# A change to a kernel

A Trainium2 kernel in raw Bass. Each change is traced through the code before it is run; then its result is given, and at the end why.

## The inputs

From the reference program:

~~~python
kernel_name = 'mk_sandwich_d1_jaxref_r4_343e3b'
_drawn_inputs = setup_inputs
def setup_inputs(seed: int=0):
    np.random.seed(seed)
    _w = jnp.asarray
    def _L0_attn_setup():
        import jax, jax.numpy as jnp
        import numpy as np
        H = 16
        G = 4
        THETA = 10000.0
        def _rope(x, cos, sin):
            x0 = x[..., ::2]
            x1 = x[..., 1::2]
            r0 = x0 * cos - x1 * sin
            r1 = x0 * sin + x1 * cos
            return jnp.stack([r0, r1], axis=-1).reshape(x.shape)
        key = jax.random.key(seed)
        ks = jax.random.split(key, 5)
        B, S, D = (2, 512, 256)
        return {'x': jax.random.normal(ks[0], (B, S, D), jnp.float32), 'Wq': jax.random.normal(ks[1], (D, D), jnp.float32) * 0.02, 'Wk': jax.random.normal(ks[2], (D, D // G), jnp.float32) * 0.02, 'Wv': jax.random.normal(ks[3], (D, D // G), jnp.float32) * 0.02, 'Wo': jax.random.normal(ks[4], (D, D), jnp.float32) * 0.02}
    _L0_attn_in = _L0_attn_setup()
    def _L0_ffn_setup():
        import jax, jax.numpy as jnp
        import numpy as np
        THRESH_FACTOR = 0.7
        def ternary_quantize(w):
            delta = THRESH_FACTOR * jnp.mean(jnp.abs(w))
            return jnp.where(w > delta, 1.0, jnp.where(w < -delta, -1.0, 0.0)).astype(w.dtype)
        key = jax.random.key(seed)
        k1, k2, k3 = jax.random.split(key, 3)
        B, S, D_IN, D_OUT = (8, 1024, 256, 256)
        inp = {'input': jax.random.normal(k1, (B, S, D_IN), dtype=jnp.float32), 'weight': jax.random.normal(k2, (D_OUT, D_IN), dtype=jnp.float32) * (1.0 / np.sqrt(D_IN)), 'alpha': jnp.ones((1,), dtype=jnp.float32), 'bias': jax.random.normal(k3, (D_OUT,), dtype=jnp.float32) * (1.0 / np.sqrt(D_IN))}
        return inp
    _L0_ffn_in = _L0_ffn_setup()
    _d = {'L0_attn_x': _L0_attn_in['x'], 'L0_attn_Wq': _L0_attn_in['Wq'], 'L0_attn_Wk': _L0_attn_in['Wk'], 'L0_attn_Wv': _L0_attn_in['Wv'], 'L0_attn_Wo': _L0_attn_in['Wo'], 'L0_ffn_weight': _L0_ffn_in['weight'], 'L0_ffn_alpha': _L0_ffn_in['alpha'], 'L0_ffn_bias': _L0_ffn_in['bias']}
    _x0 = _d['L0_attn_x']
    _d['L0_attn_x'] = jax.random.normal(jax.random.fold_in(jax.random.key(seed), 1), (8, 1024, 256), dtype=_x0.dtype)
    del _x0
    return _d
def setup_inputs(seed=0):
    import zlib
    import numpy as np
    out = dict(_drawn_inputs(seed))
    spreads = {}
    factors = {'L0_attn_Wq': 3.738, 'L0_attn_Wk': 3.697, 'L0_ffn_bias': 8.0}
    for name, (base, spread) in spreads.items():
        noise = np.random.default_rng([zlib.crc32(name.encode()), seed]).standard_normal(out[name].shape)
        drawn = base * np.exp(spread * noise) if base else spread * noise
        out[name] = jnp.asarray(drawn.astype(out[name].dtype))
    for name, factor in factors.items():
        out[name] = (out[name] * factor).astype(out[name].dtype)
    return out
~~~

## The kernel

This version passes the check below. Parts that the changes do not touch are left out, as marked.

~~~python
import concourse.bass as bass
from concourse import mybir
from contextlib import ExitStack
F32 = mybir.dt.float32
F16 = mybir.dt.float16
I32 = mybir.dt.int32
ALU = mybir.AluOpType
ACT = mybir.ActivationFunctionType
AX = mybir.AxisListType
P = 128
B, S, D = 8, 1024, 256
H, HKV = 16, 4
G = H // HKV
HD = D // H
NPAIR = HD // 2
HALF = S // 2
KT = S // P
ST = HALF // P
DT = D // P
# ... lines 20 to 28 left out
MROWS = 2
# ... lines 30 to 38 left out
LAG = 2
STEPS = HKV * KT
# ... lines 41 to 45 left out
VCOLS = 2 * HD
# ... lines 47 to 56 left out
EPI = {8: [("WO", 0, 1)], 9: [("WO", 1, 1)], 10: [("WO", 2, 1)], 11: [("WO", 3, 1)],
       20: [("HT", 0)], 22: [("HT", 1)], 25: [("FF", 0, 2)], 27: [("FF", 2, 2)]}
EPI_ALONE = {8: [("WO", 0, 1)], 9: [("WO", 1, 1)], 10: [("WO", 2, 1)], 11: [("WO", 3, 1)],
# ... lines 60 to 62 left out
A_MOM, Y_MOM, F_MOM = (9, 10, 11, 11), (15, 15, 16, 16), (27, 27, 30, 30)
INVERT, SPREAD, SCALED = {22: 0, 4: -1}, {22: 0, 4: -1}, {27: 0, 7: -1}
X_NORM_FIRST, X_NORM, A_NORM, Y_NORM, F_NORM = 8, 18, 12, 17, 31
ACT_SPLIT, BIAS = {21: 0, 23: 1}, {26: (0, 1), 28: (2, 3)}
# ... lines 67 to 91 left out
class Half:
    def __init__(self, b, qc, scores=True, maxima=STEPS, turned=range(1, HKV + 1), pro=None, pro1=None,
                 epi=None, late=None, rot=None, base=0, first=0, steps=STEPS, load_x=None, mom=None, flush=True):
        self.b, self.qc = b, qc
        self.scores = scores
        self.maxima = maxima
        self.turned = turned
        self.pro = pro
        self.pro1 = pro1
        self.epi = epi
        self.base = base
        self.first = first
        self.steps = range(first, steps)
# ... lines 105 to 107 left out
        self.mom = mom
        self.early = pro is not None and mom is not None
        self.x_mom = X_MOM_FIRST if self.early else X_MOM
        self.x_norm = X_NORM_FIRST if self.early else X_NORM
        self.x_load = X_LOAD_FIRST if self.early else X_LOAD
        self.x_split = X_SPLIT_FIRST if self.early else X_SPLIT
# ... lines 114 to 119 stand in the diff
        n = 0
        for s in self.steps:
            for i, j in enumerate(JORDER):
                if scores:
# ... lines 124 to 129 left out
    def turns(self, s):
        return s % KT == TURN and s // KT + 1 in self.turned
    def jobs(self, s):
        out = [("MT", s // KT)] if self.turns(s) else []
        if self.pro is not None:
            out += (PRO_ALONE if self.alone else PRO_EARLY if self.early else PRO).get(s, [])
# ... lines 136 to 142 stand in the diff
    def values_at(self, s):
        kinds = [job[0] for job in self.jobs_behind(s, 1)]
        if kinds and "XT" not in kinds and "HT" not in kinds:
            return {3: ALL}
        return {1: (0, 1), 3: (1, 2)}
    def jobs_behind(self, s, i):
        if i == 1 and self.scores:
            return [job for job in self.jobs(s) if job[0] != "MT"]
        if i == 3:
            return [job for job in self.jobs(s) if job[0] == "MT" or not self.scores]
# ... lines 153 to 157 left out
def sandwich_kernel(nc, x, wq, wk, wv, wo, wf, alpha, bias, rope_q, rope_k, out):
    ctx = ExitStack()
    with ctx:
        def sb(name, shape, dt):
            return ctx.enter_context(nc.sbuf_tensor(name, shape, dt))
        def sem(name):
            return ctx.enter_context(nc.semaphore(name))
# ... lines 165 to 184 left out
        heads = sb("heads", [P, 2, HALF], F32)
        pairs = sb("pairs", [P, DT, HALF], F32)
# ... lines 187 to 190 left out
        attnT = sb("attnT", [P, DT, HALF], F32)
# ... lines 192 to 195 left out
        wq_in = sb("wq_in", [P, DT, D], F32)
# ... lines 197 to 213 left out
        ident = sb("ident", [P, P], F32)
# ... lines 215 to 219 left out
        m_half = sb("m_half", [P, KT], F32)
        def stats(name, n):
            return (sb(f"{name}_bn", [P, n, 6], F32), sb(f"{name}_mv", [P, n, 2], F32),
                    sb(f"{name}_nm", [P, n], F32), sb(f"{name}_ve", [P, n], F32),
                    sb(f"{name}_rs", [P, n], F32), sem(f"{name}_joined"))
        st_x, st_a, st_y, st_f = stats("sx", KT), stats("sa", ST), stats("sy", ST), stats("sf", ST)
# ... lines 226 to 231 stand in the diff
        consts = sem("consts")
        w_cols = sem("w_cols")
        w_high = sem("w_high")
        w_parted = sem("w_parted")
# ... lines 236 to 246 left out
        x_first = [sem(f"x_first{n}") for n in range(KT // XT_TILES)]
        res_loaded = sem("res_loaded")
        ring_full = sem("ring_full")
        ring_read = sem("ring_read")
        max_full = sem("max_full")
        max_read = sem("max_read")
        max_split = sem("max_split")
        max_loaded = sem("max_loaded")
        pv_step = sem("pv_step")
        heads_read = sem("heads_read")
        heads_moved = sem("heads_moved")
# ... lines 258 to 263 stand in the diff
        y_mom = sem("y_mom")
        f_mom = sem("f_mom")
        x_norm = sem("x_norm")
        a_norm = sem("a_norm")
        y_added = sem("y_added")
        y_norm = sem("y_norm")
# ... lines 270 to 283 left out
        divided = sem("divided")
        last_added = sem("last_added")
        stored = sem("stored")
        def schedule(half, eng, prepare=None):
# ... lines 288 to 299 left out
            for b in range(B - 2):
                h = Half(b, 1, pro1=b + 1, epi=(b, 0), late=(b - 1, 1) if b > 0 else None, rot=(b + 1, 0),
                         base=at, mom=b + 2)
                half(h)
                at += h.count
                h = Half(b + 1, 0, pro=b + 2, epi=(b, 1), late=(b, 0), rot=(b + 1, 1),
                         base=at, load_x=b + 3 if b + 3 < B else None)
# ... lines 307 to 319 left out
        def at_least(eng, s, value):
            if not isinstance(value, int) or value > 0:
                eng.wait_ge(s, value)
        def root(eng, st, n, norm):
            eng.tensor_tensor(st[4][:, :], st[3][:, :], m_half[:, 0:n], ALU.pow).then_inc(norm, 1)
        def join(eng, st, n, mom, nth):
            bn, mv, nm, ve, _, joined = st
            at = nth * JOIN_OPS
            eng.wait_ge(mom, (nth + 1) * n)
# ... lines 329 to 332 left out
            eng.tensor_scalar(nm[:, :], mv[:, :, 0], -0.5, None, ALU.mult).then_inc(joined, 1)
            eng.tensor_scalar(ve[:, :], ve[:, :], 1.0 / D, EPS, ALU.mult, ALU.add).then_inc(joined, 1)
            eng.tensor_scalar(mv[:, :, 1], mv[:, :, 1], 0.5, None, ALU.mult).then_inc(joined, 1)
            eng.wait_ge(joined, at + 6)
            eng.tensor_tensor(mv[:, :, 1], mv[:, :, 1], mv[:, :, 1], ALU.mult).then_inc(joined, 1)
# ... lines 338 to 340 left out
        def normalise(eng, dst, src, st, n, norm, nth, per):
            _, _, nm, _, rs, _ = st
            eng.wait_ge(norm, RAISED + nth * per + 1)
# ... lines 344 to 372 left out
        def rotate_q(eng, h, row, a):
# ... lines 374 to 381 left out
            eng.tensor_tensor(rot_mul[:, 3, :], odd, cs[:, 0, :], ALU.mult).then_inc(rot_step, 1)
# ... lines 383 to 404 left out
        def split_x(eng, h, n):
# ... lines 406 to 410 left out
            eng.wait_ge(ring_full, h.base)
# ... lines 412 to 414 left out
        def split_weights(eng):
# ... lines 416 to 421 left out
            for src, dst in ((q, wq_parts), (k, wk_parts)):
                eng.tensor_tensor(dst[:, 1, :, :, :].rearrange("p t e n -> p (t e n)"), src,
                                  dst[:, 0, :, :, :].rearrange("p t e n -> p (t e n)"), ALU.subtract).then_inc(w_parted, 1)
        def norm_attention(eng, nth):
            normalise(eng, act, act, st_a, ST, a_norm, nth, ST + 1)
            eng.wait_ge(res_loaded, (nth + 1) * 16)
            for t in range(ST):
                eng.wait_ge(a_norm, RAISED + nth * (ST + 1) + 2 + t)
                eng.tensor_tensor(res[:, t, :], res[:, t, :], act[:, t, :], ALU.add).then_inc(y_added, 1)
        def split_act(eng, h, nth, dt):
            eng.wait_ge(ring_read, h.done("HT", dt))
            eng.tensor_copy(act_parts[:, 0, dt, :], actT[:, dt, :]).then_inc(act_part, 1)
            eng.wait_ge(act_part, nth * DT + dt + 1)
            eng.tensor_tensor(act_parts[:, 1, dt, :], actT[:, dt, :], act_parts[:, 0, dt, :], ALU.subtract)\
               .then_inc(act_split, 1)
        def add_bias(eng, h, tiles):
            for t in tiles:
                eng.wait_ge(ring_read, h.done("FF", t, 1) if h.alone else h.done("FF", t // 2 * 2, 2))
                eng.tensor_tensor(act[:, t, :], act[:, t, :], bias_sb[:, :], ALU.add).then_inc(biased, 1)
# ... lines 441 to 449 left out
        def scale_heads(eng, h, pair):
            eng.wait_ge(inv_spread, (h.pair0 + pair + 1) * 16)
            if pair < 0:
                eng.wait_ge(ring_full, h.base)
            elif h.epi is not None:
                eng.wait_ge(ring_full, h.done("WO", ST - 1, 1))
            eng.tensor_tensor(attnT[:, pair % DT, :], pairs[:, pair % DT, :], inv_rows[:, pair % DT, :], ALU.mult)\
               .then_inc(divided, 1)
        def roots(eng, h, s):
            if h.mom is not None and s == h.x_norm:
                join(eng, st_x, KT, x_mom, h.mom)
# ... lines 461 to 467 stand in the diff
                            eng.wait_ge(mom, (nth + 2) * ST + 2)
                        else:
# ... lines 470 to 476 stand in the diff
            if h.pro is not None:
                if s in h.x_split:
                    for n in h.x_split[s]:
                        split_x(eng, h, n)
            if h.rot is not None and s == Q_ROT:
                rotate_q(eng, h, *h.rot)
                split_q(eng, *h.rot)
            if h.pro1 is not None and s == 1 - LEAD:
                rotate_q(eng, h, h.pro1, 1)
                split_q(eng, h.pro1, 1)
# ... lines 487 to 500 stand in the diff
            if h.epi is not None:
                if s == F_NORM:
                    norm_forward(eng, h, nth)
        block = ctx.enter_context(nc.Block())
        @block.sync
        def _(eng):
# ... lines 507 to 511 left out
            for dst, src in ((wk_in, wk), (wq_in, wq)):
# ... lines 513 to 547 left out
            def swap_k(h):
                eng.wait_ge(ring_read, h.done("K", 1) if h.alone else h.done("K"))
# ... lines 550 to 565 left out
            def move_heads(h, g):
                eng.wait_ge(heads_read, h.group0 + g + 1)
# ... lines 568 to 571 left out
                eng.dma_start(sums[r:r + P // 2, g // 2 % 2, :], heads[1:P:VCOLS, g % 2, :])\
                   .then_inc(heads_moved, 16)
                eng.dma_start(pairs[r:r + P // 2, g // 2 % 2, :], heads[0:P:2, g % 2, :])\
                   .then_inc(heads_moved, 16)
            def store_inverses(h, pair):
                eng.wait_ge(inverted, h.pair0 + pair + 1)
                eng.dma_start(inv_dram[pair % DT, :, :].rearrange("j (k n) -> (j k) n", n=FOLD),
                              inv_sums[:, pair % DT, :]).then_inc(inv_stored, 16)
            def spread_inverses(h, pair):
                at_least(eng, divided, h.pair0 + pair)
                eng.wait_ge(inv_stored, (h.pair0 + pair + 1) * 16)
                eng.dma_start(inv_rows[:, pair % DT, :],
                              inv_dram[pair % DT, :, :].unsqueeze(1).broadcast_to([2 * G, HD, HALF]))\
                   .then_inc(inv_spread, 16)
            def half(h):
                if h.load_x is not None and h.pro is None:
                    eng.wait_ge(ring_full, h.base)
                    load_x(h.load_x)
                if h.scores or h.flush:
                    eng.wait_ge(ring_full, h.base)
# ... lines 592 to 598 stand in the diff
                        eng.wait_ge(f_norm, RAISED + (lb * 2 + lq + 1) * (ST + 2))
                        eng.dma_start(out[lb, lq * HALF:(lq + 1) * HALF, :].rearrange("(t p) d -> p t d", p=P),
                                      res[:, :, :]).then_inc(stored, 16)
                    if h.epi is not None and s == RES_LOAD:
                        load_res(*h.epi)
# ... lines 604 to 610 stand in the diff
                    if h.rot is not None and s == Q_STAGE:
                        stage_q(*h.rot)
                    if h.rot is not None and s == Q_LOAD:
                        load_q(*h.rot)
                    if h.turns(s):
                        nxt = h.qc * HKV + s // KT + 1
                        qc, g = nxt // HKV % 2, nxt % HKV
                        eng.wait_ge(ring_read, h.done("MT", s // KT))
                        for side in range(2):
# ... lines 620 to 626 stand in the diff
                        take_k(h.b + 1, s // KT - 1)
                    if h.pro is not None and s == K_SWAP:
                        swap_k(h)
                    if h.pro is not None and s == K_STAGE:
                        stage_k(h.pro)
                    if h.epi is not None and s == STEPS - 1 and h.alone:
                        eb, eq = h.epi
# ... lines 634 to 637 left out
                if h.alone and h.pro is not None:
# ... lines 639 to 648 left out
        def _(eng):
            for s in (x_norm, a_norm, y_norm, f_norm):
                eng.sem_inc(s, RAISED)
            eng.memset(ident[:, :], 0.0).then_inc(consts, 1)
            eng.memset(ident_h[:, :], 0.0).then_inc(consts, 1)
            eng.wait_ge(consts, 2)
            for m in (ident, ident_h):
                eng.affine_select(out=m[:, :], in_=m[:, :], compare_op=ALU.not_equal, fill=1.0, base=0,
# ... lines 657 to 661 left out
            eng.wait_ge(consts, CONSTS)
            def take_v(h, b, g):
                eng.tensor_copy(v_cols[:, g, :, :].rearrange("p k (c v) -> p k c v", v=2)[:, :, :, 0], v_next[:, :, g * HD:(g + 1) * HD])\
# ... lines 665 to 670 stand in the diff
                    if h.scores and h.qc == 1 and s in V_TAKEN and h.b is not LAST:
                        eng.wait_ge(ring_read, h.done("V", 3))
                        for g in V_TAKEN[s]:
                            eng.wait_ge(pv_step, (h.group0 + g + 1) * KT)
                            take_v(h, h.b + 1, g)
                    if h.alone and h.pro is not None and s == Q_ROT_FIRST:
# ... lines 677 to 681 left out
                    if h.alone and h.pro is not None and s == h.x_norm:
# ... lines 683 to 690 left out
        def _(eng):
# ... lines 692 to 711 left out
            def move(dst, src, unit=1.0):
                eng.activation(dst, src, ACT.Copy, scale=unit).then_inc(ring_read, 1)
            def columns(part):
                return (part[0] * HALF // 2, (part[0] + 1) * HALF // 2) if part else (0, HALF)
            def half(h):
                n = 0
                for s in h.steps:
                    if h.alone and h.pro is not None and s == 24:
                        stage_first_q()
# ... lines 721 to 726 stand in the diff
                        if i == 2 and (s + LEAD) % KT == 0 and h.first < s <= h.maxima:
                            high_max(h, (s + LEAD) // KT - 1)
                        if h.scores:
                            eng.wait_ge(ring_full, h.done("ST", s, j))
                            eng.activation(probs[:, s % PSLOTS, j, :], ring[:, (h.base + n) % RING, :], ACT.Exp,
# ... lines 732 to 734 left out
            def high_max(h, g):
                nth, par = h.group0 + g, g % 2
                eng.wait_ge(max_read, (nth + 1) * G * ST)
                if h.scores:
                    eng.wait_ge(ring_full, h.done("MT", g - 3) if g >= 3 else h.base)
                rows = row_max[:, par, :].rearrange("p (r n) -> p r n", r=2)
                eng.activation(max_parts[:, par, :, 0, :], rows, ACT.Copy, scale=1.0 / ROW_UNIT).then_inc(max_split, 1)
            def copy_jobs(h, jobs, n):
                for job in jobs:
                    kind, a = job[0], job[1:]
                    src = ring[:, (h.base + n) % RING, :]
                    eng.wait_ge(ring_full, h.done(*job))
# ... lines 747 to 753 left out
                    elif kind == "K":
                        if h.pro > 0:
                            eng.wait_ge(rot_step, rot_at(h.pro - 1, "K") + 2)
# ... lines 757 to 769 left out
                    elif kind == "HT":
                        eng.activation(actT[:, a[0], :], src, ACT.Copy, scale=ACT_UNIT).then_inc(ring_read, 1)
                    elif kind == "WO":
                        eng.wait_ge(f_norm, RAISED + (h.epi[0] * 2 + h.epi[1]) * (ST + 2))
# ... lines 774 to 780 left out
            def read_heads(h, g):
                nth = h.group0 + g
                eng.wait_ge(pv_step, (nth + 1) * KT)
                at_least(eng, heads_moved, (nth - 1) * 32)
                eng.activation(heads[:, g % 2, :], pv[:, :], ACT.Copy).then_inc(heads_read, 1)
            schedule(half, eng, prepare)
        @block.tensor
        def _(eng):
            eng.wait_ge(consts, CONSTS_FIRST)
            def warm(n):
                for _ in range(n):
                    eng.matmul(smax[:, 0, 0, 0:P], ident[:, :], ident[:, :], start=True, stop=True)
# ... lines 793 to 796 left out
            for dt in range(DT):
                mm = eng.matmul(smax[:, 1, 1, 0:HKV * HD], ones[:, :], wf_neg[:, dt, 0:HKV * HD],
                                start=(dt == 0), stop=(dt == DT - 1))
            mm.then_inc(summed, 1)
# ... lines 801 to 804 left out
            def maxima(h, g, part, side, c):
# ... lines 806 to 819 left out
                mm = eng.matmul(smax[:, side, c, :],
                                q_rows[at:to, qc, kv * KVP + jp, qt * P:(qt + 1) * P],
                                k_rows[at:to, kv, c * 512:(c + 1) * 512], start=True, stop=True)
                if c == 1:
                    mm.then_inc(max_full, 1)
            def values(h, s, first, last):
                step = h.group0 * KT + s
                g, kt = s // KT % HKV, s % KT
                if first == 0:
# ... lines 829 to 832 left out
                    if s >= 0:
                        eng.wait_ge(ring_read, h.done("ST", s, G - 1))
                    else:
                        eng.wait_ge(ring_read, h.base)
                cols = slice(first * HALF // 2, last * HALF // 2)
                for j in range(G):
                    mm = eng.matmul(pv[j * VCOLS:(j + 1) * VCOLS, cols], v_cols[:, g, kt, :],
                                    probs[:, s % PSLOTS, j, cols], start=(kt == 0 and first == 0),
                                    stop=(kt == KT - 1), skip_group_check=True)
                if last == 2:
                    mm.then_inc(pv_step, 1)
            def half(h):
                n = 0
                for s in h.steps:
# ... lines 847 to 853 stand in the diff
                            maxima(h, mg, mkt, 1 - i // 2, i % 2)
                        if h.scores:
                            if i == 0 and kt == 0:
                                eng.wait_ge(max_loaded, (h.group0 + g + 1) * 32)
                            at_least(eng, ring_read, h.ring_free(n))
                            at, to = j % 2 * SIDE, j % 2 * SIDE + SROWS
                            eng.matmul(ring[:, (h.base + n) % RING, :],
                                       k_rows[at:to, g, kt * P:(kt + 1) * P],
                                       q_rows[at:to, h.qc, g * KVP + j // 2, :], start=True, stop=True)\
                               .then_inc(ring_full, 1)
                            n += 1
                        if i == 1:
                            n = projections(h, h.jobs_behind(s, i), n)
                        if i in parts:
# ... lines 868 to 873 stand in the diff
                    dst = ring[:, (h.base + n) % RING, :]
                    at_least(eng, ring_read, h.ring_free(n))
                    if kind == "MT":
                        nth = h.group0 + a[0] + 1
                        par = (a[0] + 1) % 2
                        eng.wait_ge(max_split, (nth + 1) * 2)
                        mm = eng.transpose(dst[0:MROWS * G * ST, 0:P // 2].bitcast(F16),
                                           max_parts[:, par, :, :, :].rearrange("p r m n -> p (r m n)"),
                                           ident_h[:, :])
                    elif kind == "XT":
                        eng.wait_ge(x_norm, RAISED + (h.pro + 1) * (KT + 1))
                        for t in range(ST):
                            mm = eng.transpose(dst[:, t * P:(t + 1) * P],
                                               x_in[:, a[1] * ST + t, a[0] * P:(a[0] + 1) * P],
                                               ident[:, :])
                    elif kind == "K":
                        if h.alone:
                            eng.wait_ge(w_cols, 6 * DT)
                        if h.alone and a[0] == 0:
                            eng.wait_ge(abs_done, 1)
                            eng.matmul(smax[:, 0, 1, 0:1], ones[:, :], abs_sum[:, :], start=True, stop=True).then_inc(w_prep, 1)
# ... lines 895 to 898 left out
                        else:
                            eng.wait_ge(w_parted, 2)
                            eng.wait_ge(x_parted, h.pro * len(XT_JOBS))
                            products = [(wk_parts[:, wm, dt, :, :], x_parts[:, xm, dt, :])
                                        for xm, wm in PRODUCTS for dt in range(DT)]
                        first, last = (a[0] * HALF // 2, (a[0] + 1) * HALF // 2) if a else (0, HALF)
                        for k, (w, xs) in enumerate(products):
                            for half_of, eo in ((0, 0), (0, 1), (1, 0), (1, 1)):
                                tile = (half_of * 2 + eo) * NPAIR * HKV
                                mm = eng.matmul(dst[tile:tile + NPAIR * HKV, 0:last - first], w[:, eo, :],
                                                xs[:, half_of * HALF + first:half_of * HALF + last],
                                                start=(k == 0), stop=(k == len(products) - 1),
                                                skip_group_check=True)
                    elif kind == "Q" and h.alone:
                        at = a[0] * HALF + a[2] * HALF // 2
                        for dt in range(DT):
                            mm = eng.matmul(dst[:, 0:HALF // 2],
                                            wq_sb[:, dt, a[1], :, :, :].rearrange("p i r h -> p (i r h)"),
                                            xT[:, dt, at:at + HALF // 2], start=(dt == 0), stop=(dt == DT - 1))
                    elif kind == "Q":
                        eng.wait_ge(w_parted, 2)
                        eng.wait_ge(x_parted, (h.pro1 if a[0] else h.pro) * len(XT_JOBS))
                        at = a[0] * HALF
                        for k, (xm, wm) in enumerate(PRODUCTS):
                            for dt in range(DT):
                                mm = eng.matmul(dst[:, :], wq_parts[:, wm, dt, a[1], :], x_parts[:, xm, dt, at:at + HALF],
                                                start=(k + dt == 0), stop=(k == len(PRODUCTS) - 1 and dt == DT - 1))
                    elif kind == "WT":
                        eng.wait_ge(w_prep, WP_TURNED - 1)
                        for dt in range(DT):
                            for ot in range(DT):
                                mm = eng.transpose(dst[:, dt * D + ot * P:dt * D + (ot + 1) * P],
                                                   wf_tern[:, ot, dt * P:(dt + 1) * P], ident[:, :])
                    elif kind == "V":
                        if h.alone and a[0] == 0:
                            eng.wait_ge(proj_loaded, 3 * 16)
                        for t in range(2):
                            for dt in range(DT):
                                at = (2 * a[0] + t) * P
                                mm = eng.matmul(dst[:, t * HKV * HD:(t + 1) * HKV * HD],
                                                xT[:, dt, at:at + P], wv_sb[:, dt, :],
                                                start=(dt == 0), stop=(dt == DT - 1))
                    elif kind == "HT":
                        eng.wait_ge(y_norm, RAISED + (h.epi[0] * 2 + h.epi[1] + 1) * (ST + 1))
                        for t in range(ST):
# ... lines 944 to 950 stand in the diff
                    elif kind == "FF":
                        eng.wait_ge(act_split, (h.epi[0] * 2 + h.epi[1] + 1) * SPLIT_ACT)
                        for t in range(a[1]):
                            for k in range(2 * DT):
                                m, dt = k // DT, k % DT
                                at = (a[0] + t) * P
                                mm = eng.matmul(dst[:, t * D:(t + 1) * D], act_parts[:, m, dt, at:at + P],
                                                wfT[:, dt, :], start=(k == 0), stop=(k == 2 * DT - 1))
                    mm.then_inc(ring_full, 1)
# ... lines 960 to 963 left out
        def _(eng):
            def part_columns():
                for dt in range(DT):
                    for eo in range(2):
                        for side in range(2):
                            eng.tensor_scalar(wq_sb[:, dt, eo, :, side, :],
                                              wq_in[:, dt, :].rearrange("p (h r i e) -> p r e i h", h=NPH, r=2, e=2)[:, side, eo],
                                              scales[:, 0:1], W_UNIT, ALU.mult, ALU.mult).then_inc(w_cols, 1)
                        eng.tensor_scalar(wk_sb[:, dt, eo, :, :],
                                          wk_in[:, dt, :].rearrange("p (h i e) -> p e i h", h=HKV, e=2)[:, eo],
                                          scales[:, 1:2], W_UNIT, ALU.mult, ALU.mult).then_inc(w_cols, 1)
            def square_weights():
                eng.wait_ge(w_loaded, 2 * 16)
                eng.tensor_tensor(wf_tern[:, :, :], wq_in[:, :, :], wq_in[:, :, :], ALU.mult).then_inc(squared, 1)
                eng.tensor_tensor(wf_neg[:, :, 0:HKV * HD], wk_in[:, :, :], wk_in[:, :, :], ALU.mult)\
                   .then_inc(squared, 1)
            def measure_weights():
                eng.wait_ge(summed, 1)
                eng.tensor_reduce(norms[:, 0:1], smax[:, 1, 0, 0:D], AX.X, ALU.max).then_inc(normed, 1)
                eng.tensor_reduce(norms[:, 1:2], smax[:, 1, 1, 0:HKV * HD], AX.X, ALU.max).then_inc(normed, 1)
                eng.wait_ge(normed, 2)
                eng.tensor_scalar(norms[:, :], norms[:, :], NORM_LEAST, None, ALU.max).then_inc(normed, 2)
            def scale_weights():
                eng.wait_ge(rooted, 1)
                eng.tensor_scalar(units[:, :], units[:, :], ENTRY_MOST, None, ALU.mult).then_inc(scaled, 1)
# ... lines 989 to 993 left out
                eng.tensor_tensor(exp_unit[:, :], scales[:, 0:1], scales[:, 1:2], ALU.mult).then_inc(scaled, 1)
                eng.wait_ge(scaled, 3)
                eng.reciprocal(exp_unit[:, :], exp_unit[:, :]).then_inc(scaled, 1)
                eng.wait_ge(scaled, 4)
                eng.tensor_scalar(exp_unit[:, :], exp_unit[:, :], 1.25, None, ALU.mult).then_inc(scaled, 1)
# ... lines 999 to 1002 left out
                eng.tensor_scalar(exp_unit[:, :], exp_unit[:, :], SCALE, None, ALU.mult).then_inc(scaled, 1)
            def prepare_forward():
# ... lines 1005 to 1011 left out
                eng.tensor_scalar(delta[:, 1:2], delta[:, 0:1], -1.0, None, ALU.mult).then_inc(w_prep, 1)
# ... lines 1013 to 1020 left out
            def join_here(st, n, mom, nth):
                bn, mv, nm, ve = st[:4]
                at = (nth + 1) * n
                eng.wait_ge(mom, at)
                for i in range(n):
                    eng.bn_aggr(mv[:, i, :], bn[:, i, :]).then_inc(mom, 1)
                eng.wait_ge(mom, at + n)
                eng.tensor_scalar(nm[:, :], mv[:, :, 0], -1.0, None, ALU.mult).then_inc(mom, 1)
                eng.tensor_scalar(ve[:, :], mv[:, :, 1], EPS, None, ALU.add).then_inc(mom, 1)
            def due(s, when, first, last):
                at = when.index(s) if s in when else 0
                return range(at + min(first, when.count(s)), at + min(last, when.count(s)))
            def statistics(h, s, first, last):
                if h.mom is not None:
                    for t in due(s, h.x_mom, first, last):
                        if h.mom == 0:
                            eng.wait_ge(x_first[t // XT_TILES], 16)
                        elif t == 0:
                            eng.wait_ge(x_loaded, h.mom * 16)
                            eng.wait_ge(x_norm, RAISED + h.mom * (KT + 1))
                        eng.bn_stats(st_x[0][:, t, :], x_in[:, t, :]).then_inc(x_mom, 1)
# ... lines 1042 to 1062 stand in the diff
                    eng.bn_stats(st_f[0][:, t, :], act[:, t, :]).then_inc(f_mom, 1)
                    if h.alone and t == ST - 1:
                        join_here(st_f, ST, f_mom, nth)
            def reduce_max(h, g, unit):
                eng.wait_ge(max_full, (h.group0 + g) * G * ST + unit + 1)
                side, at = 1 - unit % 2, (1 - unit % 2) * KVP * ST + unit // 2
                eng.tensor_reduce(row_max[:, g % 2, at:at + 1],
                                  smax[:, side, :, :].rearrange("p c n -> p (c n)"),
                                  AX.X, ALU.max).then_inc(max_read, 1)
            def invert(h, pair):
                eng.wait_ge(heads_moved, (h.pair0 + pair + 1) * 2 * 32)
                eng.reciprocal(inv_sums[:, pair % DT, :], sums[:, pair % DT, :]).then_inc(inverted, 1)
            def split_max(h, g):
# ... lines 1076 to 1078 left out
                eng.scalar_tensor_tensor(max_parts[:, par, :, 1, :], rows, 1.0 / ROW_UNIT, max_parts[:, par, :, 0, :],
                                         ALU.mult, ALU.subtract).then_inc(max_split, 1)
            def half(h):
                for s in h.steps:
                    g, part = (s + LEAD) // KT, (s + LEAD) % KT
                    room = h.between_units(s)
                    if s < h.maxima:
                        if part == 0:
                            at_least(eng, max_split, (h.group0 + g - 1) * 2)
                        reduce_max(h, g, 2 * part)
                        statistics(h, s, 0, room)
                        reduce_max(h, g, 2 * part + 1)
                        if part == 0 and s > h.first:
                            split_max(h, g - 1)
                    else:
# ... lines 1094 to 1100 stand in the diff
                    statistics(h, s, room, KT)
                    if h.alone and h.pro is not None:
                        if s == h.x_norm - 1:
                            square_weights()
# ... lines 1105 to 1114 left out
                            eng.wait_ge(rot_first, 3)
                            eng.wait_ge(rot_other, 3)
                            eng.sem_inc(rot_step, ROT_OPS[1])
                            split_q(eng, 0, 0)
# ... lines 1119 to 1125 stand in the diff
CONSTS = 8
CONSTS_FIRST = 6
WP_TURNED = 7
def rope_tables():
# ... lines 1130 to 1154 left out
~~~

## The check

Each version is built for the chip and then run in the instruction-level simulator with its race detector on. The run must end, and the outputs must be finite and agree with the reference within bounds. A version can fail by a data race, a semaphore race, a deadlock, NaN or inf, wrong values, a read of memory that it has not written, or a refusal by the build. The simulator fills memory that was never written with NaN and refuses most reads of bytes that still belong to an earlier tile.

## Change 1, to the kernel above

~~~diff
--- before.py
+++ after.py
@@ -114,6 +114,8 @@
         self.flush = flush
         self.alone = not scores and not maxima
         self.very_first = scores and not flush
+        self.behind = 1 if scores and epi is not None and pro is None and pro1 is None else 0
+        self.last = self.alone and epi is not None
         self.group0 = b * NGROUP + qc * HKV
         self.pair0 = b * (NGROUP // 2) + qc * (HKV // 2)
         self.place = {}
@@ -136,7 +138,7 @@
         if self.pro1 is not None:
             out += (PRO1 if self.scores else PRO1_ALONE if self.alone else {}).get(s, [])
         if self.epi is not None:
-            out += (EPI_ALONE if self.alone else EPI).get(s, [])
+            out += (EPI_ALONE if self.alone else EPI).get(s - self.behind, [])
         return out
     def between_units(self, s):
         return max((ROOM.get(job[0], 0) for job in self.jobs_behind(s, 1)), default=0)
@@ -226,6 +228,11 @@
         ring = ctx.enter_context(nc.psum_tensor("ring", [P, RING, 512], F32))
         smax = ctx.enter_context(nc.psum_tensor("smax", [P, 2, 2, 512], F32))
         pv = ctx.enter_context(nc.psum_tensor("pv", [P, 512], F32))
+        fold_out = smax[:, 0, 1, 0:2 * P]
+        picked = smax[P // 2:P, 1, 0, :]
+        inv_out = smax[:, 1, 1, :]
+        pick_rows = wq_in[:, 0, :].rearrange("p (c j d) -> p c j d", c=ST, j=G)
+        inv_fold = wq_in[:, 1, :]
         w_loaded = sem("w_loaded")
         proj_loaded = sem("proj_loaded")
         late_loaded = sem("late_loaded")
@@ -258,6 +265,13 @@
         inverted = sem("inverted")
         inv_stored = sem("inv_stored")
         inv_spread = sem("inv_spread")
+        sums_folded = sem("sums_folded")
+        sums_inverted = sem("sums_inverted")
+        last_picked = sem("last_picked")
+        last_paired = sem("last_paired")
+        pick_made = sem("pick_made")
+        inverses_out = sem("inverses_out")
+        tile_scaled = sem("tile_scaled")
         v_ready = sem("v_ready")
         x_mom = sem("x_mom")
         a_mom = sem("a_mom")
@@ -461,7 +475,8 @@
                 root(eng, st_x, KT, x_norm)
             if h.epi is not None:
                 nth = h.epi[0] * 2 + h.epi[1]
-                for at, st, mom, norm in ((A_NORM, st_a, a_mom, a_norm), (Y_NORM, st_y, y_mom, y_norm),
+                for at, st, mom, norm in ((A_NORM + h.behind, st_a, a_mom, a_norm),
+                                          (Y_NORM + h.behind, st_y, y_mom, y_norm),
                                           (F_NORM, st_f, f_mom, f_norm)):
                     if s == at:
                         if h.alone:
@@ -470,7 +485,7 @@
                             join(eng, st, ST, mom, nth)
                         root(eng, st, ST, norm)
         def between(eng, h, s):
-            if s in SCALED and (h.scores if SCALED[s] >= 0 else h.flush):
+            if s in SCALED and (h.scores if SCALED[s] >= 0 else h.flush and not h.last):
                 scale_heads(eng, h, SCALED[s])
             if h.mom is not None and s == h.x_norm:
                 normalise(eng, x_in, x_in, st_x, KT, x_norm, h.mom, KT + 1)
@@ -487,14 +502,14 @@
                 split_weights(eng)
             if h.epi is not None:
                 nth = h.epi[0] * 2 + h.epi[1]
-                if s == A_NORM:
+                if s == A_NORM + h.behind:
                     norm_attention(eng, nth)
-                if s == Y_NORM:
+                if s == Y_NORM + h.behind:
                     normalise(eng, act, res, st_y, ST, y_norm, nth, ST + 1)
-                if s in ACT_SPLIT:
-                    split_act(eng, h, nth, ACT_SPLIT[s])
-                if s in BIAS:
-                    add_bias(eng, h, BIAS[s])
+                if s - h.behind in ACT_SPLIT:
+                    split_act(eng, h, nth, ACT_SPLIT[s - h.behind])
+                if s - h.behind in BIAS:
+                    add_bias(eng, h, BIAS[s - h.behind])
             if h.pro is not None and s == K_ROT:
                 rotate_k(eng, h)
                 split_k(eng, h.pro, rot_out[:, 0, :])
@@ -592,7 +607,7 @@
                 if h.scores and h.qc == 0 and h.flush:
                     take_k(h.b, HKV - 1)
                 for s in h.steps:
-                    if s % KT == LAG and ((s > LAG and h.scores) or (s == LAG and h.flush)):
+                    if s % KT == LAG and ((s > LAG and h.scores) or (s == LAG and h.flush and not h.last)):
                         move_heads(h, s // KT - 1)
                     if h.late is not None and s == STORE:
                         lb, lq = h.late
@@ -604,7 +619,7 @@
                     if h.load_x is not None and h.pro is not None and s == h.x_load:
                         eng.wait_ge(ring_full, h.done("XT", 1, 1))
                         load_x(h.load_x)
-                    if s in INVERT and (h.scores if INVERT[s] >= 0 else h.flush):
+                    if s in INVERT and (h.scores if INVERT[s] >= 0 else h.flush and not h.last):
                         store_inverses(h, INVERT[s])
                     if s == Q_LOAD_FIRST and h.very_first:
                         load_q(h.b, 1)
@@ -620,7 +635,7 @@
                             eng.dma_start(q_rows[side * SIDE + KROWS:side * SIDE + SROWS, qc, g * KVP:(g + 1) * KVP, :],
                                           max_rows[side * MROWS * KVP * ST:(side + 1) * MROWS * KVP * ST, nxt % 2, :])\
                                .then_inc(max_loaded, 16)
-                    if s in SPREAD and (h.scores if SPREAD[s] >= 0 else h.flush):
+                    if s in SPREAD and (h.scores if SPREAD[s] >= 0 else h.flush and not h.last):
                         spread_inverses(h, SPREAD[s])
                     if h.scores and h.qc == 1 and s % KT == 0 and s > 0 and h.b is not LAST:
                         eng.wait_ge(ring_full, h.done("ST", s - 1, G - 1))
@@ -665,6 +680,10 @@
                    .then_inc(v_ready, 1)
             def half(h):
                 for s in h.steps:
+                    if h.last and s == 0:
+                        eng.wait_ge(w_parted, 2)
+                        eng.tensor_copy(pick_rows, ident[:, :].rearrange("p (c j r) -> p c j r", c=ST, j=G)[:, :, :, 0:1]
+                                        .broadcast_to([P, ST, G, HD])).then_inc(pick_made, 1)
                     if h.scores and h.flush and h.qc == 0 and s == 3:
                         eng.wait_ge(pv_step, h.group0 * KT)
                         take_v(h, h.b, HKV - 1)
@@ -721,6 +740,10 @@
                         load_first_q()
                     if s % KT == LAG and ((s > LAG and h.scores) or (s == LAG and h.flush)):
                         read_heads(h, s // KT - 1)
+                    if h.last and s == LAG:
+                        eng.wait_ge(last_picked, 1)
+                        at_least(eng, divided, h.pair0 - 2)
+                        eng.activation(pairs[P // 2:P, 1, :], picked, ACT.Copy).then_inc(last_paired, 1)
                     if h.scores:
                         at_least(eng, pv_step, h.group0 * KT + s - PSLOTS + 1)
                     for i, j in enumerate(JORDER):
@@ -847,7 +870,17 @@
                     g, kt = s // KT, s % KT
                     mg, mkt = (s + LEAD) // KT, (s + LEAD) % KT
                     parts = h.values_at(s) if (h.scores and s >= LAG) or (h.flush and s < LAG) else {}
-                    if h.alone and h.epi is not None and s in WARM_AT:
+                    if h.last and s == 0:
+                        eng.wait_ge(max_read, h.group0 * G * ST)
+                        fold_sums(h, 0)
+                        eng.wait_ge(pick_made, 1)
+                        put_inverses(0)
+                    if h.last and s == LAG:
+                        fold_sums(h, 1)
+                        eng.matmul(picked, ident[:, 0:P:2], heads[:, 1, :], start=True, stop=True).then_inc(last_picked, 1)
+                        warm(WARM_FOLD)
+                        put_inverses(1)
+                    if h.last and s in WARM_AT:
                         warm(WARM_AT[s])
                     for i, j in enumerate(JORDER):
                         if s < h.maxima:
@@ -868,6 +901,19 @@
                             values(h, s - LAG, *parts[i])
                         if i != 1:
                             n = projections(h, h.jobs_behind(s, i), n)
+            def fold_sums(h, which):
+                eng.wait_ge(heads_read, h.group0 - 1 + which)
+                for c in range(ST):
+                    mm = eng.matmul(fold_out[c * VCOLS:(c + 1) * VCOLS, which * P:(which + 1) * P], ident[:, 1:P:G],
+                                    heads[:, which, c * P:(c + 1) * P], start=True, stop=True, skip_group_check=True)
+                mm.then_inc(sums_folded, 1)
+            def put_inverses(which):
+                eng.wait_ge(sums_inverted, 1 + which)
+                at = which * P // 2
+                for t in range(ST):
+                    eng.matmul(inv_out[at:at + P // 2, t * P:(t + 1) * P], pick_rows[:, t, :, :].rearrange("p j d -> p (j d)"),
+                               inv_fold[:, which * P:(which + 1) * P], start=True, stop=True, skip_group_check=True)\
+                       .then_inc(inverses_out, 1)
             def projections(h, jobs, n):
                 for job in jobs:
                     kind, a = job[0], job[1:]
@@ -944,7 +990,9 @@
                             mm = eng.transpose(dst[:, t * P:(t + 1) * P],
                                                act[:, t, a[0] * P:(a[0] + 1) * P], ident[:, :])
                     elif kind == "WO":
-                        eng.wait_ge(divided, (h.epi[0] * 2 + h.epi[1] + 1) * 2)
+                        eng.wait_ge(divided, (h.epi[0] * 2 + h.epi[1] + 1) * 2 - (1 if h.alone else 0))
+                        if h.alone:
+                            eng.wait_ge(tile_scaled, a[0] + 1)
                         for dt in range(DT):
                             mm = eng.matmul(dst[:, 0:D], attnT[:, dt, a[0] * P:(a[0] + 1) * P],
                                             wo_sb[:, dt, :], start=(dt == 0), stop=(dt == DT - 1))
@@ -1042,21 +1090,21 @@
                 if h.epi is None:
                     return
                 nth = h.epi[0] * 2 + h.epi[1]
-                for t in due(s, A_MOM, first, last):
+                for t in due(s - h.behind, A_MOM, first, last):
                     if t == 0:
                         eng.wait_ge(a_norm, RAISED + nth * (ST + 1))
                     eng.wait_ge(ring_read, h.done("WO", t, 1))
                     eng.bn_stats(st_a[0][:, t, :], act[:, t, :]).then_inc(a_mom, 1)
                     if h.alone and t == ST - 1:
                         join_here(st_a, ST, a_mom, nth)
-                for t in due(s, Y_MOM, first, last):
+                for t in due(s - h.behind, Y_MOM, first, last):
                     if t == 0:
                         eng.wait_ge(y_norm, RAISED + nth * (ST + 1))
                     eng.wait_ge(y_added, nth * ST + t + 1)
                     eng.bn_stats(st_y[0][:, t, :], res[:, t, :]).then_inc(y_mom, 1)
                     if h.alone and t == ST - 1:
                         join_here(st_y, ST, y_mom, nth)
-                for t in due(s, F_MOM, first, last):
+                for t in due(s - h.behind, F_MOM, first, last):
                     if t == 0:
                         eng.wait_ge(f_norm, RAISED + nth * (ST + 2))
                     eng.wait_ge(biased, nth * ST + t + 1)
@@ -1094,7 +1142,20 @@
                         statistics(h, s, 0, room)
                         if s == h.maxima and s > h.first:
                             split_max(h, g - 1)
-                    if s in INVERT and (h.scores if INVERT[s] >= 0 else h.flush):
+                    if h.last and s in (0, LAG):
+                        which = s // LAG
+                        eng.wait_ge(sums_folded, 1 + which)
+                        eng.reciprocal(inv_fold[:, which * P:(which + 1) * P], fold_out[:, which * P:(which + 1) * P])\
+                           .then_inc(sums_inverted, 1)
+                    if h.last and s == LAG:
+                        eng.wait_ge(heads_moved, (h.group0 - 1) * 32)
+                        eng.wait_ge(last_paired, 1)
+                        eng.wait_ge(ring_full, h.base)
+                        for t in range(ST):
+                            eng.wait_ge(inverses_out, ST + t + 1)
+                            eng.tensor_tensor(attnT[:, 1, t * P:(t + 1) * P], pairs[:, 1, t * P:(t + 1) * P],
+                                              inv_out[:, t * P:(t + 1) * P], ALU.mult).then_inc(tile_scaled, 1)
+                    if s in INVERT and (h.scores if INVERT[s] >= 0 else h.flush and not h.last):
                         invert(h, INVERT[s])
                     if h.alone and h.epi is not None:
                         between(eng, h, s)
@@ -1119,7 +1180,8 @@
             schedule(half, eng)
 WARM = 14
 WARM_BEHIND = 10
-WARM_AT = {2: 44, 12: 38, 22: 16}
+WARM_FOLD = 8
+WARM_AT = {12: 38, 22: 16}
 NORM_LEAST = 1e-30
 ENTRY_MOST = 724.0
 RAISED = 1
~~~

### Trace

**Step 1. Hunks in order.**
- `Half`: adds `behind` (0 or 1) and `last`. `jobs` shifts `EPI` by `behind`.
- Buffers: `fold_out` is bank smax(0,1), `picked` is bank (1,0) partitions 64-127, `inv_out` is bank (1,1). `pick_rows` and `inv_fold` are the two 256-element halves of `wq_in`. Seven semaphores are added.
- `roots`/`between`: A, Y, split and bias steps shift; `F_NORM` stays at 31. `scale_heads` for pair -1 is dropped in the last half.
- Sync queue: last `move_heads`, `store_inverses` and `spread_inverses` are dropped.
- Pool: builds `pick_rows`. ScalarE: copies `picked` to `pairs[64:128,1]`.
- TensorE: `fold_sums`, `put_inverses`, the pick, a warm-up and the changed WO wait.
- VectorE: shifted statistics, reciprocals, and four multiplies into `attnT[:,1]`.
- `WARM_AT` loses step 2.

**Step 2. Does the shift by one break an epilogue chain?** WO goes to 9..12, A statistics to 10,11,12,12, A norm to 13, Y statistics to 16,16,17,17, Y norm to 18, HT to 21 and 23, splits to 22 and 24, FF to 26 and 28, bias to 27 and 29, F statistics to 28,28,31,31. `F_NORM` is 31, so the join and the last statistics share a step. The join waits `f_mom` from VectorE; VectorE waits `biased`, which came at 29. No cycle results. `jobs` feeds the place table as well as both engines, so ring numbers move together. At 27, `scale_heads` precedes the bias and waits on WO 3, issued at 12. These chains hold on the printed lines.

**Step 3. Are the counts of the last half right?** Its constructor is left out; the epilogue (7,1) and `group0` 64, `pair0` 32 fit the waits. `fold_sums(h,0)` waits `heads_read` 63, so group 62 is in `heads[:,0]`. At step 2, `read_heads(h,-1)` takes group 63 into `heads[:,1]` and raises the count to 64, which `fold_sums(h,1)` awaits. Only 63 moves now occur, and VectorE waits `(64-1)*32`, all of them. WO waits `divided` at 16*2-1 = 31, because pair 31 no longer increments it; `tile_scaled` reaches 1..4 for tiles 0..3. The counts close.

**Step 4. Can the engines block each other?** At step 0 TensorE waits for `max_read` 1024, for group 62, for Pool's `pick_made` (after `w_parted` 2), and for VectorE's first reciprocal, which needs only `sums_folded` 1. TensorE then finishes the flushed values in steps 0 and 1, so ScalarE's `pv_step` wait at step 2 can be met. The pick follows, ScalarE copies, VectorE inverts, and the second put runs. Each wait points to earlier work. No deadlock is visible.

**Step 5. Is the arithmetic the same?** `ident[:,1:P:G]` picks rows 1,5,...,125: 32 odd rows, eight copies of each head's sum. Output c lands on partitions 32c..32c+31, with row j*8+r, so all 128 partitions are written before the reciprocal. `pick_rows[p,t,j,d]` is `ident[p, t*32+j*8]`, so the put gives row j*16+d the inverse for head j and query tile t. `ident[:,0:P:2]` picks value rows in the same j*16+d order, for partitions 64-127. The values agree with the old path.

**Step 6. SBUF overwrites.** Pool writes `wq_in[:,0,:]` after `w_parted` 2; the start of `split_weights` and any other late user of `wq_in` are left out. VectorE's write to `inv_fold` follows a fold on TensorE, which had waited for `w_parted` in its K jobs. `pairs[64:128,1]` was last read for pair 29, and `divided` 30 covers it. `attnT[:,1]` was read by earlier WO jobs, and `ring_full` at `h.base` covers those. Each ordering that is printed closes.

**Step 7. Operand rules.** The multiply has one PSUM input and one in SBUF; the reciprocal reads PSUM and writes SBUF. Pool touches only SBUF. In the folds, the pick and the puts TensorE's output starts are 0, 32, 64 and 96 with 32 or 64 rows. Each output is within one bank. `start=True` on the puts clears written bits only, and no group accumulates there. Nothing calls for a refusal.

**Step 8. Who uses the four smax banks at once?** Bank (0,1): the second fold comes after `put_inverses(0)`, which waited for reciprocal 0; during reciprocal 1, TensorE works in (1,0), (0,0) and then waits `sums_inverted` 2. Bank (1,0): ScalarE reads `picked` while TensorE writes other banks. Both are clean.

**Step 9. Bank (1,1), tile by tile.** `put_inverses(1)` issues four matmuls back to back into `inv_out[64:128, t*128:(t+1)*128]`, each with `.then_inc(inverses_out, 1)`, and no wait between them. VectorE runs `eng.wait_ge(inverses_out, ST + t + 1)` and reads `inv_out[:, t*P:(t+1)*P]` on all 128 partitions. For t=0 the wait is 5: the first matmul of the second put is done. Nothing holds back the second, which writes columns 128..255 of partitions 64-127 while VectorE reads columns 0..127 of the same partitions. For t=1 the wait is 6, and the third matmul is free in the same way; for t=3 the wait is 8 and no write remains.

Do the disjoint columns excuse it? One bank is 512 fp32 columns, so all four tiles lie in bank (1,1). The Trainium skill's PSUM page says that a TensorE write and a VectorE read in one bank and quadrant at once raise an error even on disjoint columns, and that guards must go by bank and quadrant. Quadrants 2 and 3 are shared here.

Could another wait hold VectorE until 8? `heads_moved`, `last_paired` and `ring_full` are all taken before the loop; `last_paired` needs ScalarE's copy of 512 columns, started after the pick. TensorE's eight warm-ups come between the pick and the put, so that copy may be late or early. If it ends after all four matmuls the overlap vanishes, but no semaphore orders it. The finding stands as unordered.

**Step 10. Weighing.** The first and only fault found is the TensorE write against the VectorE read in bank (1,1), partitions 64-127, in the last half at step 2. By byte address every access is ordered, so a check by address alone would let it through; a check by bank would report it. The other changes close. The forecast is a PSUM bank conflict, with considerable doubt over how strictly it is checked.

Verdict before the run: it fails with a data race (chance of passing: 48 in 100).

### Result

The version failed with a data race.

~~~text
PsumBankConflict: PSUM bank conflict (core 0): DVE READ(smax) and the earlier PE WRITE(smax) both use PSUM bank 6, partitions 64-95, and nothing orders them: the earlier instruction is PE instruction #8806 and engine DVE is only synchronized with PE instructions through #8803.
Prior Instruction I-22393 :  PE Matmult out=[dt.float32@smax_set+132992:[[2048, 64], [1, 128]]] in=[dt.float32@wq_in_set+384:[[512, 128], [1, 128]], dt.float32@wq_in_set+192:[[512, 128], [1, 64]]] start_tensor_calc=True stop_tensor_calc=True tile_size=(128, 64) tile_position=(0, 64)  update:S[inverses_out]++1
Current Instruction I-25387 : DVE TensorTensor wait:S[inverses_out]>=5 out=[dt.float32@attnT_set+512:[[1024, 128], [1, 128]]] in=[dt.float32@pairs_set+512:[[1024, 128], [1, 128]], dt.float32@smax_set+1536:[[2048, 128], [1, 128]]] op=AluOpType.mult  update:S[tile_scaled]++1
~~~

## Trying a fix

Step 9 found this fault. PE #8806, at `wq_in` offset 192 and bank column 384, is the t=3 matmul of `put_inverses(1)`; DVE's `inverses_out>=5` covers only the t=0 matmul, #8803. The first multiply needs all eight increments before it reads bank 6.

~~~diff
--- before.py
+++ after.py
@@ -1152,6 +1152,6 @@
                         eng.wait_ge(last_paired, 1)
                         eng.wait_ge(ring_full, h.base)
+                        eng.wait_ge(inverses_out, 2 * ST)
                         for t in range(ST):
-                            eng.wait_ge(inverses_out, ST + t + 1)
                             eng.tensor_tensor(attnT[:, 1, t * P:(t + 1) * P], pairs[:, 1, t * P:(t + 1) * P],
                                               inv_out[:, t * P:(t + 1) * P], ALU.mult).then_inc(tile_scaled, 1)
~~~

The two puts raise `inverses_out` 2 * 4 = 8 times, so the wait can be met and orders every write to the bank before the first read. TensorE needs nothing from these multiplies until WO, so no cycle arises; `tile_scaled` still counts 1 to 4. The printed TensorE code writes bank (1,1) no more afterwards. What remains is a later fault, perhaps in a left-out user of `wq_in`, that this one hid. Chance of passing: 88 in 100.

The patched version passed the check.

The run confirms that one wait for all eight increments of `inverses_out` removes the conflict and that nothing behind it fails; the patched version was not run on a chip. The patch cures the fault. It gives up the overlap of the first three multiplies with the remaining matmuls of `put_inverses(1)`, and keeps the four-step `tile_scaled` hand-over to WO. The printed lines show no second place to mend.

## Why change 1 failed

The deciding rule is the guard by bank and quadrant from the Trainium skill's PSUM page, which the check enforces. Before the change the last multiply read `inv_rows` in SBUF, so no engine read a half-filled PSUM bank there. For the maxima, `max_full` rises only after both banks of a side are written; whatever holds TensorE back from writing a side again during a read stands in left-out lines.

A chip would be harmed too when the two overlap: the page reports `PSUM_COLLISION` and wrong data for a TensorE write against a VectorE read, disjoint columns included. How often they would overlap here was not measured.

The trace in hindsight. Step 9 decided it, and what it says of the four tiles and of the waits holds. The `group0` 64 and `pair0` 32 of step 3 rest on a left-out constructor, and step 6 rests partly on left-out users of `wq_in`. The doubt in step 10 over how strictly banks are checked is settled: the checker goes by bank, not by address. The patched version shows that nothing else here trips the check.

To carry over. When a change has one engine consume a PSUM bank tile by tile while TensorE is still filling later tiles of it, compare each wait's count with the last write to that bank and quadrant, not with the write of the tile being read; a later write there is also safe if TensorE waits for the read before it issues that write.
